# A change to a kernel

A Trainium2 kernel in raw Bass. Each change is traced through the code before it is run; then its result is given, and at the end why.

## The inputs

From the reference program:

~~~python
kernel_name = 'mk_seq_preln_d1_jaxref_r8_549cf1'
_drawn_inputs = setup_inputs
def setup_inputs(seed: int=0):
    np.random.seed(seed)
    _w = jnp.asarray
    def _L0_attn_setup():
        import jax, jax.numpy as jnp
        import numpy as np
        EPS = 1e-05
        HEADS = 16
        DIM_HEAD = 64
        SCALE = DIM_HEAD ** (-0.5)
        def _layernorm(x, g, b):
            mu = jnp.mean(x, axis=-1, keepdims=True)
            var = jnp.var(x, axis=-1, keepdims=True)
            return (x - mu) * jax.lax.rsqrt(var + EPS) * g + b
        key = jax.random.key(seed)
        ks = jax.random.split(key, 4)
        b, n, dim = (2, 256, 128)
        inner = HEADS * DIM_HEAD
        x = jax.random.normal(ks[0], (b, n, dim), dtype=jnp.float32)
        Wq = jax.random.normal(ks[1], (dim, inner), dtype=jnp.float32) * dim ** (-0.5)
        Wkv = jax.random.normal(ks[2], (dim, 2 * DIM_HEAD), dtype=jnp.float32) * dim ** (-0.5)
        Wo = jax.random.normal(ks[3], (inner, dim), dtype=jnp.float32) * inner ** (-0.5)
        return {'x': x, 'ln1_g': jnp.ones((dim,), jnp.float32), 'ln1_b': jnp.zeros((dim,), jnp.float32), 'Wq': Wq, 'Wkv': Wkv, 'Wo': Wo, 'ln2_g': jnp.ones((dim,), jnp.float32), 'ln2_b': jnp.zeros((dim,), jnp.float32)}
    _L0_attn_in = _L0_attn_setup()
    def _L0_ffn_setup():
        import jax, jax.numpy as jnp
        import numpy as np
        H = 128
        F = 512
        E = 8
        TOP_K = 2
        B, S = (1, 256)
        key = jax.random.key(seed)
        k0, k1, k2, k3 = jax.random.split(key, 4)
        hidden_states = jax.random.normal(k0, (B, S, H), dtype=jnp.float32)
        gate_w = jax.random.normal(k1, (E, H), dtype=jnp.float32) * 0.02
        gate_up_w = jax.random.normal(k2, (E, 2 * F, H), dtype=jnp.float32) * 0.02
        down_w = jax.random.normal(k3, (E, H, F), dtype=jnp.float32) * 0.02
        return {'hidden_states': hidden_states, 'gate_w': gate_w, 'gate_up_w': gate_up_w, 'down_w': down_w}
    _L0_ffn_in = _L0_ffn_setup()
    _d = {'L0_attn_x': _L0_attn_in['x'], 'L0_attn_ln1_g': _L0_attn_in['ln1_g'], 'L0_attn_ln1_b': _L0_attn_in['ln1_b'], 'L0_attn_Wq': _L0_attn_in['Wq'], 'L0_attn_Wkv': _L0_attn_in['Wkv'], 'L0_attn_Wo': _L0_attn_in['Wo'], 'L0_attn_ln2_g': _L0_attn_in['ln2_g'], 'L0_attn_ln2_b': _L0_attn_in['ln2_b'], 'L0_ffn_gate_w': _L0_ffn_in['gate_w'], 'L0_ffn_gate_up_w': _L0_ffn_in['gate_up_w'], 'L0_ffn_down_w': _L0_ffn_in['down_w']}
    _x0 = _d['L0_attn_x']
    _d['L0_attn_x'] = jax.random.normal(jax.random.fold_in(jax.random.key(seed), 1), (4, 512, 128), dtype=_x0.dtype)
    del _x0
    return _d
def setup_inputs(seed=0):
    import zlib
    import numpy as np
    out = dict(_drawn_inputs(seed))
    spreads = {'L0_attn_ln1_g': (1.0, 0.2),
     'L0_attn_ln1_b': (0.0, 0.1),
     'L0_attn_ln2_g': (1.0, 0.2),
     'L0_attn_ln2_b': (0.0, 0.1)}
    factors = {'L0_ffn_gate_w': 8.0, 'L0_ffn_gate_up_w': 8.0, 'L0_ffn_down_w': 8.0}
    for name, (base, spread) in spreads.items():
        noise = np.random.default_rng([zlib.crc32(name.encode()), seed]).standard_normal(out[name].shape)
        drawn = base * np.exp(spread * noise) if base else spread * noise
        out[name] = jnp.asarray(drawn.astype(out[name].dtype))
    for name, factor in factors.items():
        out[name] = (out[name] * factor).astype(out[name].dtype)
    return out
~~~

## The kernel

This version passes the check below. Parts that the changes do not touch are left out, as marked.

~~~python
from contextlib import ExitStack
import concourse.bass as bass
from concourse import mybir
F32 = mybir.dt.float32
F32R = mybir.dt.float32r
U32 = mybir.dt.uint32
ALU = mybir.AluOpType
ACT = mybir.ActivationFunctionType
AX_X = mybir.AxisListType.X
P = 128
HEADS = 16
DH = 64
EPS = 1e-5
UH = 8
UP = UH // 2
JT = 4
TOP_K = 2
Q_SLOTS = 10
# ... lines 19 to 22 left out
def attention_schedule(units):
    slots, lead = UH * JT, MAX_LEAD
    placed = []
    def place(slot, order, kind, u, a):
        placed.append((slot, order, (kind, u, a)))
    for n, kind in enumerate(IN_STEPS):
        place(FIRST_V_AT if kind in ("V", "VC") else -1000 + n, 4, kind, 0, 0)
        for b in range(1, units // 2):
            place(2 * slots * (b - 1) + IN_AT[n] + (LATER if b == 1 else 0), 4, kind, b, 0)
    for b in range(units // 2 - 1):
        at, lag = (AFTER_AT, 2) if b < units // 2 - 2 else (LATE_AFTER_AT, 0.25)
        for n, kind in enumerate(AFTER_STEPS):
            place(2 * slots * (b + 1) + at[n], 4, kind, b, 0)
        for n in range(TOP_K * JT if b < units // 2 - 2 else EARLY_SENDS):
            place(2 * slots * (b + 1) + at[AFTER_STEPS.index("PLACE")] + lag * n, 4.5, "SEND", b, n)
    for pair in range(units * UP):
        u, p = divmod(pair, UP)
        at = (-30, -11, *FIRST_Q_AT)[pair] if pair < 4 else 8 * pair - 19 - lead
        place(at, 3, "Q", u, p)
        place(at + 1, 3, "QHI", u, p)
        place(-8 if pair == 1 else at + 1, 4, "QLO", u, p)
        for jt in range(JT):
            place(8 * pair + PV_AT[jt], 2, "PV", u, p * JT + jt)
        place(8 * pair + PV_AT[-1] + 1, 1, "RAW", u, p)
    for n in range(units * slots):
        u, a = divmod(n, slots)
        place(n, 0, "EXP", u, a)
        place(n - 15 if n < 12 else (n - 12) // 2 if n < 32 else n - 16 - lead, 1, "MAX", u, a)
    for n, (head, _) in enumerate(shifts(units)):
        place(FIRST_SHIFT_AT[n] if n < 2 else JT * head - lead + 1, 3, "SHIFT", n, 0)
    for u in range(units):
        after = slots * (u + 1)
        if u < units - 1:
            place(after + SUM_AT[0], 5, "SUM", u, 0)
            place(after + SUM_AT[1], 5, "SUM", u, 1)
            for n, kind in enumerate(RECIP_STEPS):
# ... lines 59 to 65 stand in the diff
            for n, (kind, a) in enumerate(LAST_STEPS):
                place(after + LAST_SUM_AT[1] + 1, 9 + n, kind, u, a)
    return [step for _, _, step in sorted(placed, key=lambda entry: entry[:2])]
MAX_LEAD = 6
IN_STEPS = ("STAT0", "APPLY0", "XT", "XL", "K", "KL", "V", "VC")
IN_AT = (5, 13, 17, 17, 21, 22, 25, 26)
# ... lines 72 to 79 stand in the diff
LAST_SUM_AT = (-7, 4)
LAST_STEPS = (("SUMS", 0), ("SPREAD", 0), ("RECIP", 0), ("GATHER", 0), ("NORM", 0), ("NORM", 1), ("OUT", 0),
              ("NORM", 2), ("OUT", 1), ("NORM", 3), ("OUT", 2), ("OUT", 3))
FIRST_Q_AT = (-3, 3)
# ... lines 84 to 93 left out
ROW = P + 2
# ... lines 95 to 103 left out
def kernel_body(nc, x, ln1_g, ln1_b, wq, wkv, wo, ln2_g, ln2_b, gate_wT, gate_upT, downT,
                              eye, head_rows, sum_rows, low_parts, lower, out):
    NB, S, D = x.shape
    T = NB * S
    TPB = S // P
    E = gate_wT.shape[1]
    F = gate_upT.shape[2] // 2
    FC = F // P
    UNITS = NB * HEADS // UH
    PAIRS = HEADS // 2
    SCALE = float(DH) ** -0.5
    assert D == P and S == 4 * P and JT == TPB and UNITS == 2 * NB
# ... lines 116 to 127 left out
    steps = attention_schedule(UNITS)
# ... lines 129 to 131 left out
    with ExitStack() as whole:
        def sb(stack, name, shape, dt=F32):
            return stack.enter_context(nc.sbuf_tensor(name, shape, dt))
        def ps(stack, name, shape):
            return stack.enter_context(nc.psum_tensor(name, shape, F32))
        def sem(name):
            return whole.enter_context(nc.semaphore(name))
# ... lines 139 to 153 left out
        before = sb(whole, "before", [P, P])
# ... lines 155 to 185 left out
        steps_more = sb(whole, "steps_more", [P, E, JS])
        steps_old = sb(whole, "steps_old", [P, E, JS])
        lengths = sb(whole, "lengths", [P, 2 * E])
        ends = sb(whole, "ends", [P, 2 * E])
# ... lines 190 to 196 stand in the diff
        headsel = sb(whole, "headsel", [P, UP, P], F32R)
        sums = sb(whole, "sums", [P, S])
        spread = sb(whole, "spread", [P, SPREAD])
        rinv = sb(whole, "rinv", [P, SPREAD])
        halves = sb(whole, "halves", [P, 2, SPREAD], F32R)
        rhl = sb(whole, "rhl", [P, S], F32R)
        raw = sb(whole, "raw", [P, RAW_SLOTS, S])
        ao = sb(whole, "ao", [P, 2, S])
        wof = sb(whole, "wof", [P, PAIRS, P])
        q_ps = ps(whole, "q_ps", [P, S])
        pv_ps = ps(whole, "pv_ps", [P, S])
        sum_ps = ps(whole, "sum_ps", [P, S])
        y_ps = ps(whole, "y_ps", [P, S])
        assert (NB - 1) % 2 == 1 and E == EXPERTS and S % SLOT == 0
# ... lines 211 to 241 left out
        w_in = [sem(f"w_in{e}") for e in range(E)]
# ... lines 243 to 253 left out
        def link_pool(pool, ins):
            ins.then_inc(pool_own, 1)
            count["pool"] += 1
            pool.wait_ge(pool_own, count["pool"])
# ... lines 258 to 270 left out
        def ln_rsqrt(pool, twice=False):
# ... lines 272 to 279 left out
            nc.gpsimd.tensor_tensor(offset[:, :], neg_mean[:, :], rstd[:, :], ALU.mult).then_inc(ln_rstd, 1)
        def ln_apply(act, dst, src, tiles=range(TPB)):
# ... lines 282 to 321 left out
        def after_scalar(act, kind, b, bank):
            if b == LB and kind in ("YT", "YADD", "XNORM"):
                return
            if kind == "YT":
                act.wait_ge(y_turned, b + 1)
                nc.scalar.activation(z[:, :, :], bank[:, :].rearrange("p (t d) -> p t d", d=P),
                                     ACT.Copy).then_inc(z_ready, 1)
# ... lines 329 to 336 left out
            if kind == "X3T":
                act.wait_ge(x3_turned, b + 1)
                nc.scalar.activation(x3T[:, :], bank[:, :], ACT.Copy).then_inc(x3T_ready, 1)
                act.wait_ge(x3_ready, b + 1)
                nc.scalar.activation(xr[:, 1, :, 0:P], xr[:, 0, :, 0:P], ACT.Copy).then_inc(x3_copied, 1)
# ... lines 342 to 419 left out
        def after_vector(dve, kind, b, bank):
# ... lines 421 to 429 left out
            if kind == "CHOOSE0":
# ... lines 431 to 433 left out
                nc.vector.tensor_tensor(pr[:, :, :], logits, most[:, :].unsqueeze(2).broadcast_to([P, TPB, E]),
                                        ALU.subtract).then_inc(logit_less, 1)
# ... lines 436 to 548 left out
        def part_ends(dve, n):
            part = slice(n * E, (n + 1) * E)
            other = lengths[:, part].unsqueeze(1).broadcast_to([P, E, E])
            link(dve, nc.vector.tensor_tensor(cmp[:, n, :, :], other, tri[:, :, :], ALU.mult))
            link(dve, nc.vector.tensor_reduce(ends[:, part], cmp[:, n, :, :], AX_X, ALU.add))
            link(dve, nc.vector.tensor_tensor(ends[:, part], ends[:, part], lengths[:, part], ALU.add))
        def set_list(dve, first, count):
            link(dve, nc.vector.tensor_scalar(tile_j[:, 0:count], tile_j[:, 0:count], float(JS - 1), float(SLOT), ALU.min,
                                              ALU.mult))
            link(dve, nc.vector.scalar_tensor_tensor(out=tile_j[:, 0:count], in0=tile_e[:, 0:count], scalar=float(T),
                                                     in1=tile_j[:, 0:count], op0=ALU.mult, op1=ALU.add))
# ... lines 560 to 563 left out
        def list_rest(dve, kind):
            links = [P, REST, 2 * E]
            if kind == "LIST0":
                link(dve, nc.vector.tensor_reduce(more[:, :], steps_more[:, :, :], AX_X, ALU.add))
                link(dve, nc.vector.tensor_tensor(lengths[:, E:2 * E], more[:, :], starts[:, E:2 * E], ALU.subtract))
# ... lines 569 to 571 left out
            if kind == "LIST1":
# ... lines 573 to 575 left out
                link(dve, nc.vector.tensor_tensor(jumps[:, :], lengths[:, :], jumps[:, :], ALU.subtract))
                link(dve, nc.vector.tensor_scalar(second[:, :], tile_e[:, :], float(E) - 0.5, float(-E), ALU.is_gt, ALU.mult))
                link(dve, nc.vector.tensor_tensor(tile_e[:, :], tile_e[:, :], second[:, :], ALU.add))
            if kind == "LIST2":
                link(dve, nc.vector.tensor_tensor(passed[:, :, :], passed[:, :, :],
                                                  jumps[:, :].unsqueeze(1).broadcast_to(links), ALU.mult))
                link(dve, nc.vector.tensor_reduce(tile_j[:, :], passed[:, :, :], AX_X, ALU.add))
                link(dve, nc.vector.tensor_tensor(tile_j[:, :], places[:, :], tile_j[:, :], ALU.subtract))
                link(dve, nc.vector.tensor_tensor(tile_j[:, :], tile_j[:, :], starts[:, 0:1].broadcast_to([P, REST]),
                                                  ALU.add))
            if kind == "LIST3":
                set_list(dve, FIRST_TILES, REST)
# ... lines 588 to 595 stand in the diff
        names = """wkv_in wq_in wo_in ones_set wkv_split wq_split headsel_set
# ... lines 597 to 608 stand in the diff
        vector_heads = [h for h in range(UNITS * UH) if vector_sums(h)]
        vec_sum = sem("vec_sum")
        def sums_done(eng, heads):
            eng.wait_ge(head_sum, sum(h < heads for h in gpsimd_heads))
            if any(h < heads for h in vector_heads):
                eng.wait_ge(vec_sum, sum(h < heads for h in vector_heads))
        def tail_vector(dve, kind, u, a):
            if kind == "RECIP":
                dve.wait_ge(spread_in, 32 * (u + 1))
                link(dve, nc.vector.reciprocal(rinv[:, :], spread[:, :]))
                if u >= 1:
                    dve.wait_ge(rhl_in, 32 * u)
                link(dve, nc.vector.tensor_copy(halves[:, 0, :], rinv[:, :]))
                nc.vector.tensor_tensor(halves[:, 1, :], rinv[:, :], halves[:, 0, :].bitcast(F32),
                                        ALU.subtract).then_inc(recip_done, 1)
            if kind == "NORM":
                k = u * UP + a
# ... lines 626 to 632 stand in the diff
            if kind == "SPREAD":
                sp.wait_ge(sums_copied, u + 1)
                if u >= 1:
                    sp.wait_ge(recip_done, u)
                for half in range(2):
                    sp.dma_start(spread[half * P // 2:(half + 1) * P // 2, :],
                                 sums[half:P:32, :]).then_inc(spread_in, 16)
            if kind == "GATHER":
                sp.wait_ge(recip_done, u + 1)
                if u >= 1:
                    sp.wait_ge(norm_mm, u * UP)
                else:
                    sp.wait_ge(consts_set, 1)
                for part in range(2):
                    sp.dma_start(rhl[part * LOW_ROW:part * LOW_ROW + UH, :].bitcast(F32),
                                 halves[:, part, :].bitcast(F32)).then_inc(rhl_in, 16)
        def tail_scalar(act, kind, u, a):
            if kind == "SUMS":
                act.wait_ge(sum_mm, 2 * (u + 1))
                if u >= 1:
                    act.wait_ge(spread_in, 32 * u)
                nc.scalar.activation(sums[:, :], sum_ps[:, :], ACT.Copy).then_inc(sums_copied, 1)
            if kind == "RAW":
                k = u * UP + a
                act.wait_ge(pv_mm, k + 1)
# ... lines 658 to 663 stand in the diff
                if b >= 1:
                    act.wait_ge(y_turned, b)
# ... lines 666 to 672 stand in the diff
                sums_done(pe, 4 * (k + 1))
                if a == 0 and u >= 1:
                    pe.wait_ge(ao_ready, u * UP)
                for i in range(4):
                    last = nc.tensor.matmul(sum_ps[32 * i:32 * i + 32, :],
                                            sumsel[:, a, :],
                                            psums[:, (4 * k + i) % SUM_SLOTS, :],
                                            start=(a == 0), stop=(a == 1), skip_group_check=True)
                last.then_inc(sum_mm, 1)
            if kind == "NORM":
                k = u * UP + a
                pe.wait_ge(rhl_in, 32 * (u + 1))
                if k >= 1:
                    pe.wait_ge(ao_ready, k)
                nc.tensor.matmul(sum_ps[:, :], headsel[:, a, :], rhl[:, :], start=True,
                                 stop=True).then_inc(norm_mm, 1)
# ... lines 689 to 706 stand in the diff
            xl = sb(att, "xl", [P, 2, S], F32R)
            wqh = sb(att, "wqh", [P, HEADS * DH], F32R)
            wql = sb(att, "wql", [P, HEADS * DH], F32R)
            gcol = sb(att, "gcol", [P, 1])
            bcol = sb(att, "bcol", [P, 1])
            xn = x3
            xnT = z[:, :, :].rearrange("p t d -> p (t d)")
            khh = sb(att, "khh", [P, 2, S], F32R)
            kly = sb(att, "kly", [P, 2, S], F32R)
            v = sb(att, "v", [P, 2, TPB, DH])
            wkh = sb(att, "wkh", [P, P], F32R)
            wkl = sb(att, "wkl", [P, P], F32R)
            wvh = sb(att, "wvh", [P, DH], F32R)
            wvl = sb(att, "wvl", [P, DH], F32R)
            less_max = sb(att, "less_max", [P, 2, 32], F32R)
# ... lines 722 to 728 stand in the diff
            wv_raw = prob[:, 1, 0, P:P + DH]
            hs_raw = raw[:, RAW_SLOTS - 1, :].rearrange("p (u n) -> p u n", n=P)
            max_ps = ps(att, "max_ps", [P, 2, S])
            s_ps = ps(att, "s_ps", [P, 2, S])
# ... lines 733 to 738 left out
            block = att.enter_context(nc.Block())
            @block.sync
            def _(sp):
                sp.dma_start(x1[:, 0:TPB, :], x_t[0]).then_inc(x1_in[0], 16)
                for dst, src in ((ident[:, :], eye), (gcol[:, :], ln1_g.rearrange("(p o) -> p o", o=1)),
                                 (bcol[:, :], ln1_b.rearrange("(p o) -> p o", o=1)),
                                 (sumsel[:, :, :], sum_rows)):
                    sp.dma_start(dst, src).then_inc(consts_in, 16)
# ... lines 747 to 750 left out
                sp.dma_start(wof[:, :, :], wo.rearrange("(c p) n -> p c n", p=P)).then_inc(wo_in, 16)
                for half in range(2):
                    for part in range(2):
                        row = part * LOW_ROW + half * UH // 2
                        sp.dma_start(hs_raw[row:row + UH // 2, :, :],
                                     head_rows[half + 2 * part:P:32, :, :]).then_inc(hs_in, 16)
                for b in range(1, NB):
                    sp.dma_start(x1[:, b * TPB:(b + 1) * TPB, :], x_t[b]).then_inc(x1_in[b], 16)
                for dst, src in ((g2[:, :], ln2_g.partition_broadcast(P)), (b2[:, :], ln2_b.partition_broadcast(P)),
                                 (gw[:, :], gate_wT), (tri[:, :, :], lower)):
                    sp.dma_start(dst, src).then_inc(consts2_in, 16)
                for kind, u, a in steps:
                    tail_sync(sp, kind, u)
                    if kind == "SHIFT":
# ... lines 765 to 768 left out
                        for h in range(0, heads, 2):
                            slot = (head + h) % Q_SLOTS
                            first = (head % 4 + h) * JT
                            sp.dma_start(q_hm[DH:DH + 1, slot:slot + 2, :].bitcast(F32),
                                         mrow[first:first + 2 * JT, u % 2, :].bitcast(F32)).then_inc(mrow_in[u % 2], 16)
                        if u == 0:
                            sp.wait_ge(blank_set, 1)
                        for n in range(4 * u, min(4 * u + 4, FILLS)):
                            sp.dma_start(sorted_rows[n * S:(n + 1) * S, :].rearrange("(p r) c -> p r c", r=TPB),
# ... lines 778 to 785 stand in the diff
                    load_rows(sp, k, xs_early[:, k, :])
            @block.gpsimd
            def _(pool):
                nc.gpsimd.memset(idle_rows.bitcast(F32), 0.0).then_inc(idle_set, 1)
                nc.gpsimd.memset(minus_half[:, :], -0.5).then_inc(half_set, 1)
                pool.wait_ge(half_set, 1)
                def split(raw_ap, high, low, done):
                    link_pool(pool, nc.gpsimd.tensor_scalar(high, raw_ap, 1.0, 1.0, ALU.mult, ALU.mult))
                    nc.gpsimd.tensor_tensor(low, raw_ap, high.bitcast(F32), ALU.subtract).then_inc(done, 1)
                def set_constants(pool):
                    link_pool(pool, nc.gpsimd.memset(blank[:, :, :], 0.0))
                    nc.gpsimd.memset(blank[:, :, P + 1].bitcast(U32), NOWHERE).then_inc(blank_set, 1)
                    link_pool(pool, nc.gpsimd.memset(ones[:, :], 1.0))
                    nc.gpsimd.affine_select(out=before[:, :], in_=ones[:, :], pattern=[[1, P]],
                                            compare_op=ALU.is_gt, fill=0.0, base=0, channel_multiplier=-1)
                    nc.gpsimd.iota(ids[:, :, :, :], pattern=[[S, NB], [T, TOP_K], [1, TPB]], base=0,
# ... lines 802 to 809 left out
                for kind, u, a in steps:
                    if kind == "STAT0":
                        ln_rsqrt(pool, twice=True)
                    if kind == "STAT0" and u == 0:
                        pool.wait_ge(wkv_in, 48)
                        split(wk_raw, wkh[:, :], wkl[:, :], wkv_split)
                        split(wv_raw, wvh[:, :], wvl[:, :], wkv_split)
                        pool.wait_ge(wq_in, 16)
                        for first, end in zip(WQ_PAIRS, WQ_PAIRS[1:]):
                            part = slice(first * P, end * P)
                            split(wq_raw[:, part], wqh[:, part], wql[:, part], wq_split)
                    if kind == "Q":
                        k = u * UP + a
                        pool.wait_ge(q_hi, 2 * (k + 1))
                        slots = slice(2 * k % Q_SLOTS, 2 * k % Q_SLOTS + 2)
                        nc.gpsimd.tensor_scalar(q_hm[0:DH, slots, :], q_hl[0:DH, slots, :].bitcast(F32),
                                                1.0, 1.0, ALU.mult, ALU.mult).then_inc(q_top, 1)
                        if k == 0:
                            link_pool(pool, nc.gpsimd.memset(headsel[:, :, :].bitcast(F32), 0.0))
                            link_pool(pool, nc.gpsimd.memset(rhl[:, :].bitcast(F32), 0.0))
                            pool.wait_ge(hs_in, 64)
                            for part in range(2):
                                held = slice(part * LOW_ROW, part * LOW_ROW + UH)
                                nc.gpsimd.tensor_scalar(headsel[held, :, :], hs_raw[held, :, :], 1.0, 1.0, ALU.mult,
                                                        ALU.mult).then_inc(headsel_set, 1)
                                pool.wait_ge(headsel_set, part + 1)
                            set_constants(pool)
                    if kind == "EXP" and a % JT == JT - 1:
                        head = u * UH + a // JT
                        if not vector_sums(head):
# ... lines 840 to 843 left out
                            nc.gpsimd.tensor_tensor(fold[:, :, :], prob[:, head % 4, 0:2, :],
                                                    prob[:, head % 4, 2:4, :], ALU.add).then_inc(prob_folded, 1)
                            pool.wait_ge(prob_folded, done + 1)
                            if head >= SUM_SLOTS:
# ... lines 848 to 853 stand in the diff
                                                ALU.subtract).then_inc(xl_ready, 1)
                    if (kind, u) == ("YT", 0) or (kind == "VC" and u >= 1):
                        add_offset(pool, u)
                    if kind in AFTER_STEPS:
# ... lines 858 to 861 left out
            def _(dve):
                nc.vector.memset(kly[DH:DH + 1, :, :].bitcast(F32), 1.0).then_inc(ones_set, 1)
                link(dve, nc.vector.memset(less_max[:, :, :].bitcast(F32), 0.0))
                for kind, u, a in steps:
# ... lines 866 to 869 left out
                    if (kind, u) == ("APPLY0", 0):
                        dve.wait_ge(ln_rstd, 1)
                        for t in range(TPB // 2, TPB):
                            last = nc.vector.tensor_scalar(xn[:, t, :], x1[:, t, :], neg_mean[:, t:t + 1],
                                                           rstd[:, t:t + 1], ALU.add, ALU.mult)
                        last.then_inc(xn_ready, 1)
                    if kind == "XT":
# ... lines 877 to 882 left out
                        nc.vector.tensor_scalar(xnT[:, :], q_ps[:, :], gcol[:, :], bcol[:, :], ALU.mult,
                                                ALU.add).then_inc(xnT_sb, 1)
                    if kind == "XL" and b == 0:
                        dve.wait_ge(xh_ready, 1)
                        nc.vector.tensor_tensor(xl[:, 0, :], xnT[:, :], xh[:, 0, :].bitcast(F32),
                                                ALU.subtract).then_inc(xl_ready, 1)
                    if kind == "KL":
                        dve.wait_ge(kh_ready, b + 1)
                        nc.vector.tensor_tensor(kly[0:DH, b % 2, :], k_bank(b)[0:DH, :],
                                                khh[0:DH, b % 2, :].bitcast(F32),
                                                ALU.subtract).then_inc(kl_ready, 1)
                    if kind == "QLO":
                        for hd in range(2):
                            h = 2 * (u * UP + a) + hd
                            dve.wait_ge(q_hi, h + 1)
                            nc.vector.tensor_tensor(q_hl[DH:P, h % Q_SLOTS, :], q_ps[DH * hd:DH * hd + DH, :],
                                                    q_hl[0:DH, h % Q_SLOTS, :].bitcast(F32),
                                                    ALU.subtract).then_inc(q_lo, 1)
# ... lines 901 to 912 left out
                    if kind == "SHIFT":
# ... lines 914 to 918 left out
                        for n in range(P // 32):
                            part = slice(32 * n, 32 * n + 32)
# ... lines 921 to 939 left out
            def _(act):
                for kind, u, a in steps:
# ... lines 942 to 947 left out
                    if kind == "XT":
                        act.wait_ge(xnT_sb, b + 1)
                        if b >= 2:
                            act.wait_ge(q_mm, (b - 1) * PAIRS)
                        nc.scalar.activation(xh[:, b % 2, :], xnT[:, :], ACT.Copy).then_inc(xh_ready, 1)
                    if kind == "K":
                        act.wait_ge(k_mm, b + 1)
                        nc.scalar.activation(khh[:, b % 2, :], k_bank(b)[:, :], ACT.Copy).then_inc(kh_ready, 1)
                    if kind == "VC":
                        act.wait_ge(v_mm, b + 1)
                        nc.scalar.activation(v[:, b % 2, :, :], q_ps[:, 0:TPB * DH].rearrange("p (t d) -> p t d", d=DH),
                                             ACT.Copy).then_inc(v_ready, 1)
                    if kind == "QHI":
# ... lines 961 to 964 left out
                        for hd in range(2):
                            nc.scalar.activation(q_hl[0:DH, (2 * k + hd) % Q_SLOTS, :], q_ps[DH * hd:DH * hd + DH, :],
                                                 ACT.Copy).then_inc(q_hi, 1)
# ... lines 968 to 987 left out
            def _(pe):
# ... lines 989 to 1004 left out
                for kind, u, a in steps:
# ... lines 1006 to 1049 left out
                    if kind == "EXP":
# ... lines 1051 to 1059 left out
                        if a % (2 * JT) == 0:
                            pe.wait_ge(q_top, u * UP + i // 2 + 1)
# ... lines 1062 to 1064 left out
                        slot = k // JT % Q_SLOTS
                        nc.tensor.matmul(s_ps[:, k % 2, :], khh[:, b % 2, keys], q_hl[:, slot, :],
                                         start=True, stop=False)
                        nc.tensor.matmul(s_ps[:, k % 2, :], kly[0:DH + 1, b % 2, keys],
                                         q_hm[0:DH + 1, slot, :],
                                         start=False, stop=True).then_inc(score_mm, 1)
                    if kind == "PV":
                        pair, jt = divmod(a, JT)
                        k = u * UP + pair
# ... lines 1074 to 1082 left out
                                                    stop=(jt == JT - 1))
                        if jt == JT - 1:
                            last.then_inc(pv_mm, 1)
                    if (kind, u, a) == ("SUM", last_unit, 1):
# ... lines 1087 to 1097 stand in the diff
            EOW = 16
            xs_first = sb(moe, "xs_first", [P, FIRST_TILES - EARLY_ROWS, ROW])
            xeh = sb(moe, "xeh", [P, 2, P], F32R)
            xel = sb(moe, "xel", [P, 2, P], F32R)
            xe = sb(moe, "xe", [P, 2, P])
            gl = sb(moe, "gl", [P, 2, F])
            ha = sb(moe, "ha", [P, 2, F])
            ht = sb(moe, "ht", [P, 2, F])
            spare = sb(moe, "spare", [P, 1])
            xs_rest = psums[:, :, :].rearrange("p k c -> p (k c)")[:, 0:REST * ROW].rearrange("p (k c) -> p k c", c=ROW)
            eow = raw[:, :, :].rearrange("p k c -> p (k c)")[:, 0:EOW * P].rearrange("p (k c) -> p k c", c=P)
            part_in = raw_w[:, 0:NB * TOP_K * S].rearrange("p (b n t d) -> p b n t d", b=NB, n=TOP_K, t=TPB)
            gate_ps = ps(moe, "gate_ps", [P, 2, F])
            up_ps = ps(moe, "up_ps", [P, 2, F])
# ... lines 1112 to 1114 left out
            def down_ps(k):
                return (y_ps if k >= TWO_BANKS and k % 2 else sum_ps)[:, 0:P]
            bank = y_ps
# ... lines 1118 to 1121 left out
            names = """wh_ready wd_in xt_mm xeh_ready xel_ready gate_mm up_mm gelu_done ha_ready ht_mm ht_ready
                eow_ready out_ready out_sent wl_ready wl_pool""".split()
# ... lines 1124 to 1132 left out
            ROW_SENDS = range(SEND_AT, SEND_AT + TOP_K * TPB * 2 // 3 + 1)
# ... lines 1134 to 1137 left out
            def results_due(k):
                due = 0
                for turn in range(3, k + 1):
                    step = 1
                    if turn in ROW_SENDS:
                        step = 0
                    elif turn >= ROW_SENDS.stop:
                        step = 1 + (turn - ROW_SENDS.stop) % 2
# ... lines 1146 to 1148 left out
            def low_gate_up(eng, e, done):
                eng.wait_ge(wh_ready, e + 1)
                cols = slice(e * GU, (e + 1) * GU)
                eng.tensor_tensor(wl[:, cols], raw_w[:, cols], wh[:, cols].bitcast(F32), ALU.subtract).then_inc(done, 1)
            def low_gate_up_pieces(pool, e):
                pool.wait_ge(wh_ready, e + 1)
                for n in range(2):
                    cols = slice(e * GU + n * F, e * GU + (n + 1) * F)
                    nc.gpsimd.tensor_tensor(wl[:, cols], raw_w[:, cols], wh[:, cols].bitcast(F32),
                                            ALU.subtract).then_inc(wl_pool, 1)
# ... lines 1159 to 1230 left out
            def _(dve):
                def x_low(k):
# ... lines 1233 to 1235 left out
                    nc.vector.tensor_tensor(xel[:, k % 2, :], xt_ps[:, :], xeh[:, k % 2, :].bitcast(F32),
                                            ALU.subtract).then_inc(xel_ready, 1)
                def hidden(k):
# ... lines 1239 to 1242 left out
                    nc.vector.tensor_tensor(ha[:, k % 2, :], up_ps[:, k % 2, :], gl[:, k % 2, :],
                                            ALU.mult).then_inc(ha_ready, 1)
                def weigh(k):
# ... lines 1246 to 1248 left out
                    nc.vector.tensor_scalar(eow[:, k % EOW, :], down_ps(k), rows(k)[:, P:P + 1], None,
                                            ALU.mult).then_inc(eow_ready, 1)
# ... lines 1251 to 1279 left out
            def _(act):
                def high_weights(e):
                    gate_up = slice(e * GU, (e + 1) * GU)
                    act.wait_ge(w_in[e], 16)
                    nc.scalar.activation(wh[:, gate_up], raw_w[:, gate_up], ACT.Copy).then_inc(wh_ready, 1)
                def x_high(k):
# ... lines 1286 to 1288 left out
                    nc.scalar.activation((xe if k < RAW_TILES else xeh)[:, k % 2, :], xt_ps[:, :],
                                         ACT.Copy).then_inc(xeh_ready, 1)
# ... lines 1291 to 1295 left out
                def take_turned(k):
# ... lines 1297 to 1299 left out
                    nc.scalar.activation(ht[:, k % 2, :], ht_ps[:, :], ACT.Copy).then_inc(ht_ready, 1)
# ... lines 1301 to 1334 left out
            def _(pe):
                def turn_in(k):
                    if k == 0:
                        pe.wait_ge(raw_ready, UNITS * UP)
# ... lines 1339 to 1353 left out
                def turn_hidden(k):
# ... lines 1355 to 1357 left out
                    for c in range(FC):
                        part = slice(c * P, (c + 1) * P)
                        last = nc.tensor.transpose(ht_ps[:, part], ha[:, k % 2, part], ident[:, :])
                    last.then_inc(ht_mm, 1)
                def down(k):
# ... lines 1363 to 1365 left out
                    else:
                        pe.wait_ge(ao_ready, UNITS * UP)
# ... lines 1368 to 1383 left out
                def up(k):
                    if k >= 2:
                        pe.wait_ge(ha_ready, k - 1)
                    times(up_ps[:, k % 2, :], k, F).then_inc(up_mm, 1)
# ... lines 1388 to 1394 left out
                for e in range(E):
                    pe.wait_ge(w_in[e], 16)
# ... lines 1397 to 1402 left out
                tail_tensor(pe, "NORM", last_unit, 0)
                gate(2)
                tail_tensor(pe, "NORM", last_unit, 1)
                tail_tensor(pe, "OUT", last_unit, 0)
                tail_tensor(pe, "NORM", last_unit, 2)
                turn_hidden(0)
                tail_tensor(pe, "OUT", last_unit, 1)
                tail_tensor(pe, "NORM", last_unit, 3)
                up(2)
                tail_tensor(pe, "OUT", last_unit, 2)
                tail_tensor(pe, "OUT", last_unit, 3)
# ... lines 1414 to 1443 left out
        for part in range(2):
# ... lines 1445 to 1464 left out
    data = {
        "x": plain("L0_attn_x"), "ln1_g": plain("L0_attn_ln1_g"), "ln1_b": plain("L0_attn_ln1_b"),
        "wq": plain("L0_attn_Wq"), "wkv": plain("L0_attn_Wkv"), "wo": plain("L0_attn_Wo"),
        "ln2_g": plain("L0_attn_ln2_g"), "ln2_b": plain("L0_attn_ln2_b"),
        "gate_wT": turned("L0_ffn_gate_w", 1, 0), "gate_upT": turned("L0_ffn_gate_up_w", 0, 2, 1),
        "downT": turned("L0_ffn_down_w", 0, 2, 1), **constants(),
# ... lines 1471 to 1480 left out
~~~

## The check

Each version is built for the chip and then run in the instruction-level simulator with its race detector on. The run must end, and the outputs must be finite and agree with the reference within bounds. A version can fail by a data race, a semaphore race, a deadlock, NaN or inf, wrong values, a read of memory that it has not written, or a refusal by the build. The simulator fills memory that was never written with NaN and refuses most reads of bytes that still belong to an earlier tile.

## Change 1, to the kernel above

~~~diff
--- before.py
+++ after.py
@@ -59,7 +59,10 @@
                 place(after + RECIP_AT[n], 5, kind, u, 0)
             for c in range(UP):
                 place(after + NORM_AT[c], 5, "NORM", u, c)
-                place(after + NORM_AT[c] + OUT_LAG, 5, "OUT", u, c)
+                if u < SPLIT_UNITS:
+                    place(after + HIGH_AT[c], 5, "HIGH", u, c)
+                    place(after + LOW_AT[c], 5, "LOW", u, c)
+                place(after + OUT_AT[c], 5, "OUT", u, c)
         else:
             for c, at in enumerate(LAST_SUM_AT):
                 place(after + at, 6, "SUM", u, c)
@@ -72,8 +75,13 @@
 AFTER_AT = (29, 30, 33, 45, 51, 52, 54, 54, 55, 57, 58, 60, 61, 63, 65, 67, 69, 84, 88, 92, 95)
 LATE_AFTER_AT = (29, 30, 33, 40, 45, 47, 48, 48, 49, 50, 52, 53, 54, 54.5, 55, 55, 56, 58, 59, 60, 61)
 PV_AT = (6, 8, 9, 11)
-NORM_AT = (14, 17, 19, 22)
-OUT_LAG = 5
+NORM_AT = (14, 16, 19, 21)
+HIGH_AT = (15, 17, 20, 22)
+LOW_AT = (18, 18, 22, 22)
+OUT_AT = (21, 23, 25, 27)
+HL_SLOTS = 3
+FIRST_WEIGHTS = 4
+SPLIT_UNITS = 6
 RECIP_STEPS = ("SUMS", "SPREAD", "RECIP", "GATHER")
 RECIP_AT = (6, 6, 9, 9)
 SUM_AT = (-7, 5)
@@ -190,7 +198,6 @@
         starts = sb(whole, "starts", [P, 2 * E + 1])
         jumps = sb(whole, "jumps", [P, 2 * E])
         second = sb(whole, "second", [P, REST])
-        raw_w = sb(whole, "raw_w", [P, E * 2 * F])
         xs_early = sb(whole, "xs_early", [P, EARLY_ROWS, ROW])
         psums = sb(whole, "psums", [P, SUM_SLOTS, S])
         sumsel = sb(whole, "sumsel", [P, 3, 32])
@@ -588,8 +595,8 @@
         tile_expert = []
         def load_expert(pe, k):
             tile_expert.append(pe.value_load(tile_at[0:1, 0, k:k + 1], min_val=0, max_val=E - 1))
-        def load_gate_up(sp, e):
-            sp.dma_start(raw_w[:, e * 2 * F:(e + 1) * 2 * F], gate_upT[e]).then_inc(w_in[e], 16)
+        def load_gate_up(sp, e, dst):
+            sp.dma_start(dst, gate_upT[e]).then_inc(w_in[e], 16)
         def load_rows(sp, k, dst):
             at = sp.value_load(tile_at[0:1, 1, k:k + 1], min_val=0, max_val=(E + 1) * T - SLOT)
             sp.dma_start(dst, sorted_rows[bass.ds(at, SLOT), :]).then_inc(xs_in[tile_in(k)], 16)
@@ -597,12 +604,12 @@
             x_turned xnT_sb xh_ready xl_ready k_mm kh_ready kl_ready v_mm v_ready
             q_mm q_hi q_lo q_top max_mm max_done mrow_ready score_mm exp_done
             pv_mm raw_ready prob_folded head_sum sum_mm recip_done norm_mm ao_ready
-            out_mm sums_copied spread_in rhl_in hs_in""".split()
+            out_mm sums_copied spread_in rhl_in hs_in ah_ready al_ready wo_split""".split()
         (wkv_in, wq_in, wo_in, ones_set, wkv_split, wq_split, headsel_set,
          x_turned, xnT_sb, xh_ready, xl_ready, k_mm, kh_ready, kl_ready, v_mm, v_ready,
          q_mm, q_hi, q_lo, q_top, max_mm, max_done, mrow_ready, score_mm, exp_done,
          pv_mm, raw_ready, prob_folded, head_sum, sum_mm, recip_done, norm_mm, ao_ready,
-         out_mm, sums_copied, spread_in, rhl_in, hs_in) = [sem(n) for n in names]
+         out_mm, sums_copied, spread_in, rhl_in, hs_in, ah_ready, al_ready, wo_split) = [sem(n) for n in names]
         def vector_sums(head):
             return head // UH == last_unit and head % UH in VECTOR_HEADS
         gpsimd_heads = [h for h in range(UNITS * UH) if not vector_sums(h)]
@@ -626,7 +633,10 @@
                 dve.wait_ge(norm_mm, k + 1)
                 dve.wait_ge(raw_ready, k + 1)
                 if k >= 2:
-                    dve.wait_ge(out_mm, k - 1)
+                    if k - 2 < SPLIT_UNITS * UP:
+                        dve.wait_ge(al_ready, k - 1)
+                    else:
+                        dve.wait_ge(out_mm, k - 1)
                 nc.vector.tensor_tensor(ao[:, k % 2, :], sum_ps[:, :], raw[:, k % RAW_SLOTS, :],
                                         ALU.mult).then_inc(ao_ready, 1)
         def tail_sync(sp, kind, u):
@@ -658,6 +668,13 @@
                 if k >= RAW_SLOTS:
                     act.wait_ge(ao_ready, k - RAW_SLOTS + 1)
                 nc.scalar.activation(raw[:, k % RAW_SLOTS, :], pv_ps[:, :], ACT.Copy).then_inc(raw_ready, 1)
+            if kind == "HIGH":
+                k = u * UP + a
+                act.wait_ge(ao_ready, k + 1)
+                if k >= HL_SLOTS:
+                    act.wait_ge(out_mm, k - HL_SLOTS + 1)
+                nc.scalar.activation(hl[:, 0, k % HL_SLOTS, :], ao[:, k % 2, :],
+                                     ACT.Copy).then_inc(ah_ready, 1)
             if kind == "OUT" and (u * UP + a) % PAIRS == PAIRS - 1:
                 b = (u * UP + a) // PAIRS
                 act.wait_ge(out_mm, PAIRS * (b + 1))
@@ -666,7 +683,7 @@
                 if b >= 1:
                     act.wait_ge(logit_mm, b)
                 nc.scalar.activation(yT[:, :], y_ps[:, :], ACT.Copy).then_inc(y_ready, 1)
-        def tail_tensor(pe, kind, u, a):
+        def tail_tensor(pe, kind, u, a, split=None):
             b = u // 2
             if kind == "SUM":
                 k = 2 * u + a
@@ -689,18 +706,37 @@
             if kind == "OUT":
                 k = u * UP + a
                 c = k % PAIRS
-                pe.wait_ge(ao_ready, k + 1)
+                woh, wol, hl = split or (None, None, None)
                 if k == 0:
                     pe.wait_ge(wo_in, 16)
                 if c == 0 and b >= 1:
                     pe.wait_ge(y_ready, b)
-                nc.tensor.matmul(y_ps[:, :], wof[:, c, :], ao[:, k % 2, :], start=c == 0,
-                                 stop=c == PAIRS - 1).then_inc(out_mm, 1)
+                slot = k % HL_SLOTS
+                if u >= SPLIT_UNITS:
+                    pe.wait_ge(ao_ready, k + 1)
+                    nc.tensor.matmul(y_ps[:, :], wof[:, c, :], ao[:, k % 2, :], start=c == 0,
+                                     stop=c == PAIRS - 1).then_inc(out_mm, 1)
+                else:
+                    pe.wait_ge(wo_split, min(k, PAIRS - 1) + 1)
+                    pe.wait_ge(ah_ready, k + 1)
+                    nc.tensor.matmul(y_ps[:, :], woh[:, c, :], hl[:, 0, slot, :], start=c == 0, stop=False)
+                    nc.tensor.matmul(y_ps[:, :], wol[:, c, :], hl[:, 0, slot, :], start=False, stop=False)
+                    pe.wait_ge(al_ready, k + 1)
+                    nc.tensor.matmul(y_ps[:, :], woh[:, c, :], hl[:, 1, slot, :], start=False,
+                                     stop=c == PAIRS - 1).then_inc(out_mm, 1)
         last_pv = max(n for n, step in enumerate(steps) if step[0] == "PV")
-        tail_steps = [step for step in steps[last_pv:] if step[0] in ("RAW", *RECIP_STEPS, "NORM", "OUT")]
+        tail_steps = [step for step in steps[last_pv:] if step[0] in ("RAW", *RECIP_STEPS, "NORM", "HIGH", "LOW", "OUT")]
         assert all(step in tail_steps or step[0] in ("PV", "SUM") for step in steps[last_pv:])
         steps = [step for step in steps if step not in tail_steps]
         with ExitStack() as att:
+            GU = 2 * F
+            raw_first = sb(att, "raw_first", [P, FIRST_WEIGHTS * GU])
+            with ExitStack() as split_units:
+                woh = sb(split_units, "woh", [P, PAIRS, P], F32R)
+                hl = sb(split_units, "hl", [P, 2, HL_SLOTS, S], F32R)
+            raw_late = sb(att, "raw_late", [P, (E - FIRST_WEIGHTS) * GU])
+            wol = sb(att, "wol", [P, PAIRS, P], F32R)
+            assert PAIRS * P + 2 * HL_SLOTS * S == (E - FIRST_WEIGHTS) * GU
             q_hl = sb(att, "q_hl", [P, Q_SLOTS, S], F32R)
             q_hm = sb(att, "q_hm", [P, Q_SLOTS, S], F32R)
             xh = sb(att, "xh", [P, 2, S], F32R)
@@ -722,7 +758,7 @@
             mrow = sb(att, "mrow", [32, 2, P], F32R)
             prob = sb(att, "prob", [P, 4, JT, S])
             fold = sb(att, "fold", [P, 2, S])
-            blank = raw_w[:, 0:TPB * ROW].rearrange("p (t c) -> p t c", c=ROW)
+            blank = raw_first[:, 0:TPB * ROW].rearrange("p (t c) -> p t c", c=ROW)
             idle_rows = q_hm[:, Q_SLOTS - 1, :]
             wq_raw = prob[:, 0, 0:2, :].rearrange("p a s -> p (a s)")
             wk_raw = prob[:, 1, 0, 0:P]
@@ -778,8 +814,12 @@
                                          blank[:, :, :]).then_inc(rows_filled, 16)
                     if kind == "V" and u == NB - 1:
                         sp.wait_ge(rows_filled, 16 * FILLS)
-                        for e in range(E):
-                            load_gate_up(sp, e)
+                        for e in range(FIRST_WEIGHTS):
+                            load_gate_up(sp, e, raw_first[:, e * GU:(e + 1) * GU])
+                    if (kind, u, a) == ("OUT", SPLIT_UNITS - 1, UP - 1):
+                        sp.wait_ge(out_mm, SPLIT_UNITS * UP)
+                        for n in range(E - FIRST_WEIGHTS):
+                            load_gate_up(sp, FIRST_WEIGHTS + n, raw_late[:, n * GU:(n + 1) * GU])
                 sp.wait_ge(tiles_ready, 1)
                 sp.wait_ge(rows_sent, 16 * TOP_K * TPB * (LB - 1))
                 for k in range(EARLY_ROWS):
@@ -848,6 +888,23 @@
                                 pool.wait_ge(sum_mm, (head - SUM_SLOTS) // 4 + 1)
                             nc.gpsimd.tensor_tensor(psums[:, head % SUM_SLOTS, :], fold[:, 0, :], fold[:, 1, :],
                                                     ALU.add).then_inc(head_sum, 1)
+                        if 2 <= head < 2 + PAIRS:
+                            if head == 2:
+                                pool.wait_ge(wo_in, 16)
+                            part = head - 2
+                            link_pool(pool, nc.gpsimd.tensor_scalar(woh[:, part, :], wof[:, part, :], 1.0, 1.0, ALU.mult,
+                                                                    ALU.mult))
+                            nc.gpsimd.tensor_tensor(wol[:, part, :], wof[:, part, :], woh[:, part, :].bitcast(F32),
+                                                    ALU.subtract).then_inc(wo_split, 1)
+                    if kind == "LOW":
+                        k = u * UP + a
+                        slot = k % HL_SLOTS
+                        if k >= HL_SLOTS:
+                            pool.wait_ge(out_mm, k - HL_SLOTS + 1)
+                        pool.wait_ge(ao_ready, k + 1)
+                        pool.wait_ge(ah_ready, k + 1)
+                        nc.gpsimd.tensor_tensor(hl[:, 1, slot, :], ao[:, k % 2, :], hl[:, 0, slot, :].bitcast(F32),
+                                                ALU.subtract).then_inc(al_ready, 1)
                     if kind == "XL" and u >= 1:
                         pool.wait_ge(xh_ready, u + 1)
                         nc.gpsimd.tensor_tensor(xl[:, u % 2, :], xnT[:, :], xh[:, u % 2, :].bitcast(F32),
@@ -1087,11 +1144,12 @@
                         pe.wait_ge(tiles_ready, 1)
                         for k in range(OPEN):
                             load_expert(pe, k)
-                    tail_tensor(pe, kind, u, a)
+                    tail_tensor(pe, kind, u, a, (woh, wol, hl))
                     if kind in AFTER_STEPS:
                         after_tensor(pe, kind, u, q_ps)
         with ExitStack() as moe:
             GU, DN = 2 * F, FC * P
+            raw_w = sb(moe, "raw_w", [P, E * GU])
             wh = sb(moe, "wh", [P, E * GU], F32R)
             wl = sb(moe, "wl", [P, E * GU], F32R)
             wd = sb(moe, "wd", [P, E * DN])
~~~

### Trace

1. Hunks in order.
 - Schedule: OUT moves to OUT_AT, NORM_AT becomes (14,16,19,21), and HIGH and LOW steps are placed for u < SPLIT_UNITS = 6.
 - `raw_w` leaves `whole`.
 - `load_gate_up` takes `dst`.
 - Three semaphores are added: `ah_ready`, `al_ready`, `wo_split`.
 - DVE NORM waits on `al_ready` or `out_mm`.
 - ACT HIGH writes `hl[:,0]`.
 - PE OUT issues three float32r matmuls in units 0 to 5 and one fp32 matmul in units 6 and 7.
 - `att` gets `raw_first`, `woh` and `hl` (released), `raw_late` over them, and `wol`.
 - `blank` moves to `raw_first`.
 - Sync loads experts 4..7 after OUT(5,3).
 - Pool splits `wof` and does LOW.
 - `moe` allocates `raw_w` first.

2. Memory overlay. `woh` is 8*128 = 1024 floats and `hl` is 2*3*512 = 3072, so 4096 together. `raw_late` is 4*1024 = 4096. `raw_first` (4096) plus `raw_late` gives the 8192 floats of `raw_w`, which is the first allocation of `moe`. With stack-like allocation, expert e sits at the same offset under both names. `wol` adds 4 KiB to `att`; the total cannot be formed from the printed lines.

3. Can the late weight DMA overwrite live `woh` or `hl`? Sync does `sp.wait_ge(out_mm, SPLIT_UNITS * UP)`, which is 24. `out_mm` is raised by the third matmul of each OUT. PE matmuls complete in program order, so at 24 every read of `woh` and `hl` is over. The HIGH and LOW writes for k <= 23 precede those matmuls through `ah_ready` and `al_ready`. `wol` is outside the overlay. `blank` is covered by `sp.wait_ge(rows_filled, 16 * FILLS)`.

4. Who writes `woh` and `wol` before use? Pool, at the EXP ends of heads 2..9, parts 0..7, the last near slot 39. OUT(0,0) is at 32+21 = 53 and waits `wo_split` >= 1; k=7 waits 8. `link_pool` orders the `woh` write before its read in the subtraction. The operands are SBUF, so they are legal for Pool. `wo_in` is waited at head 2.

5. `hl` slots. HIGH(3) uses slot 0 and waits `out_mm` >= 1; LOW(3) waits the same. Both reuse slot 0 only after OUT(0) finished. A middle trip, k=10, uses slot 1 and waits `out_mm` >= 8, so OUT(7) is done. The last, k=23, uses slot 2 and waits 21. LOW also waits `ah_ready` k+1, so it reads a finished high part.

6. `ao` slots. For k=2, NORM waits `al_ready` >= 1, raised by LOW(0). LOW(0) waited on HIGH(0), so both readers of `ao[:,0]` are done. For k=24 and 25 the wait is `al_ready` 23 and 24. From k=26 it is `out_mm` >= k-1, which covers the fp32 matmul that reads `ao` directly. No data race.

7. Can the steps progress in units 0 to 5? Relative to `after`:
 - NORM(2) at 19 needs LOW(0) at 18.
 - NORM(3) at 21 needs LOW(1) at 18.
 - HIGH(3) and LOW(3) at 22 need OUT(0) at 21.
 - OUT(0..3) at 21, 23, 25, 27 need LOW at 18, 18, 22, 22.

 Every wait points backwards in the common step order, so these units cannot lock through these waits.

8. Now unit 6, which has no LOW. `after` = 224. NORM is at 238, 240, 243, 245 and OUT at 245, 247, 249, 251. DVE NORM(6,2) is k=26 and runs `dve.wait_ge(out_mm, k - 1)`, so `out_mm` >= 25. That is OUT(6,0), at 245, two slots later. The wait points forward. Before the change OUT(6,0) was at 224+14+5 = 243, the same slot as NORM(6,2) and placed earlier by the stable sort, so it pointed backwards.

9. Does the forward wait alone lock PE? At 245, OUT(6,0) and NORM(6,3) both have order 5. The loop over `c` places OUT(6,0) first. PE's NORM(6,3) needs `ao_ready` >= 27, the result DVE is withholding, but it comes after OUT(6,0). Those two alone still progress.
 Next, NORM(6,3), k=27, is at 245 and waits `out_mm` >= 26, which is OUT(6,1) at 247. PE reaches it after its own NORM(6,3), whose need (NORM(6,2)) is met by then. So the pair survives if nothing between needs DVE.

10. What lies between? MAX ends at 255-22 = 233, Q at 223 and QLO at 224, so these do not matter. The AFTER steps of batch b = units//2-2 = 2 use LATE_AFTER_AT from 192: entries 10 and 11 fall at 244 and 245, entries 12 to 15 at 246, 246.5, 247 and 247, all with order 4. DVE, held at (243,5), cannot run entries 10 and 11 until PE passes them. Held again at (245,5), it cannot run 12 to 15 until PE has passed those and reached (247,5).

11. Do PE or ACT need DVE inside those windows? AFTER_STEPS and most of `after_vector` and `after_tensor` are left out, so the exact kinds at entries 10 to 15 cannot be named. The printed parts show a chain through several engines: YT turned by PE, X3T copied by ACT, logits, CHOOSE0 on DVE raising `logit_less`, a `before` triangle beside PLACE, then SENDs. If any PE entry among 12 to 15 waits for a DVE entry among 12 to 15, or entry 11 for entry 10, PE never reaches the OUT that DVE awaits.
 ACT is a second route: if it waits for a held DVE step it stops its EXPs, and PE's score matmuls use only two `s_ps` banks, so PE could stop too. A routing chain packed at one slot or less per entry leaves little room to avoid both.

12. RAW in the window: RAW(7,1) at 244 waits `ao_ready` >= 30-RAW_SLOTS. The four slots needed by `eow` give at most 26, already reached by NORM(6,1) at 240. Adds nothing.

13. Unit 7 runs in the tail. NORM(7,0), k=28, waits `out_mm` >= 27, OUT(6,2) at 249, inside `att`. PE's printed tail issues OUT(7,0) before NORM(7,2), so that part keeps order. Sync at OUT(5,3), slot 219, waits on earlier PE work only.

14. Weighing. Buffer reuse, overlay and new operands close on `out_mm`, `al_ready`, `ah_ready`, `wo_split` and `rows_filled`. The fault that stands out is the forward wait in unit 6: NORM at 243 and 245 against OUT at 245 and 247, across six steps of batch 2's routing. The closing dependency is in unprinted lines, so it is likely and not certain. The forecast is that DVE waits on `out_mm` 25 or 26 while PE waits, directly or through ACT, on a later DVE routing step, and the run stops there.

Verdict before the run: it deadlocks (chance of passing: 33 in 100).

### Result

The version read memory that it had not written, or went out of bounds.

~~~text
RuntimeError: Attempt to read data for sbuf tensor raw_w (id: 95) accessed memory that's potentially conflicting with
  - raw_first (line 142, 
~~~

## Trying a fix

The message, cut after "line 142,", says that a read through `raw_w` (id 95) met bytes that belong to `raw_first`. The change takes `raw_w` out of `whole`. `load_gate_up` now fills `raw_first` and `raw_late`, both closed with `att`, and `raw_w = sb(moe, "raw_w", [P, E * GU])` is a new tensor that nothing fills. `high_weights` reads `raw_w` after `w_in[e]`; the check refuses this although the offsets agree. Experts 4 to 7, loaded under `raw_late`, carry the same slip. A repair can write and read all eight experts through one tensor alive in both phases. Left-out lines likely use `raw_w` too, so its name and full width stay. It goes back into `whole`, its second half laid over the released `woh` and `hl`.

~~~diff
--- before.py
+++ after.py
@@ -199,4 +199,9 @@
         jumps = sb(whole, "jumps", [P, 2 * E])
         second = sb(whole, "second", [P, REST])
+        with ExitStack() as split_units:
+            sb(split_units, "first_half", [P, FIRST_WEIGHTS * 2 * F])
+            woh = sb(split_units, "woh", [P, PAIRS, P], F32R)
+            hl = sb(split_units, "hl", [P, 2, HL_SLOTS, S], F32R)
+        raw_w = sb(whole, "raw_w", [P, E * 2 * F])
         xs_early = sb(whole, "xs_early", [P, EARLY_ROWS, ROW])
         psums = sb(whole, "psums", [P, SUM_SLOTS, S])
@@ -731,9 +736,6 @@
         with ExitStack() as att:
             GU = 2 * F
-            raw_first = sb(att, "raw_first", [P, FIRST_WEIGHTS * GU])
-            with ExitStack() as split_units:
-                woh = sb(split_units, "woh", [P, PAIRS, P], F32R)
-                hl = sb(split_units, "hl", [P, 2, HL_SLOTS, S], F32R)
-            raw_late = sb(att, "raw_late", [P, (E - FIRST_WEIGHTS) * GU])
+            raw_first = raw_w[:, 0:FIRST_WEIGHTS * GU]
+            raw_late = raw_w[:, FIRST_WEIGHTS * GU:E * GU]
             wol = sb(att, "wol", [P, PAIRS, P], F32R)
             assert PAIRS * P + 2 * HL_SLOTS * S == (E - FIRST_WEIGHTS) * GU
@@ -1150,5 +1152,4 @@
         with ExitStack() as moe:
             GU, DN = 2 * F, FC * P
-            raw_w = sb(moe, "raw_w", [P, E * GU])
             wh = sb(moe, "wh", [P, E * GU], F32R)
             wl = sb(moe, "wl", [P, E * GU], F32R)
~~~

Loads and reads of all eight experts now share `raw_w`. The placeholder takes 4096 floats, `woh` and `hl` 4096 more, and `raw_w` 8192 over them, so neither phase grows. The wait for `out_mm` 24 still guards the second half. New risk: the first half of `raw_w` is written while `woh` and `hl` are in use, which needs ownership kept by byte. ACT reached expert reads after its attention steps, so the forecast deadlock is unlikely; later faults may remain. Chance of passing: 77 in 100.

The patched version passed the check.

The run bears out the cause: loads and expert reads share one `raw_w`, and no waiting was added. If the offsets agreed before, as inferred, the program still moves the same data in the same order, so the patch satisfies the check's rule of ownership and mends nothing that a chip would meet. It gives up nothing of the early and late loads; `woh` and `hl` still share its second half. "Nothing fills" may be too wide: `part_in` is a view of `raw_w` that left-out lines may fill; what holds is that no weight load fills `raw_w` in the failing version. That ACT had reached the expert reads, and that left-out lines use `raw_w`, were guesses. The patched version was not run on a chip.

## Why change 1 failed

The rule comes from the check: most reads of bytes that still belong to an earlier tile are refused, so an equal address is not enough to make one tensor's data readable through another. Before the change a single `raw_w` in `whole` took the loads and served the reads, so the question never arose.

On a chip the failing version likely reads the right bytes: `w_in[e]` orders load and read, and the sizes match. Only the checker objects, provided the offsets coincide as the overlap with `raw_first` suggests; not run.

The trace in hindsight. Step 2 went wrong. It had the decisive fact, "expert e sits at the same offset under both names", and treated equal address as enough. It never asked through which tensor the bytes had been written. Step 14 repeats the slip when it counts the overlay as closed: the semaphores it names order the accesses, but do not make bytes of `raw_first` readable through `raw_w`.

Steps 8 to 11 count the slots correctly: NORM(6,2) at 243 does wait for OUT(6,0) at 245. Step 11 then turned the forward wait into a likely lock through a dependency it could not name, and step 14 made that the forecast. The patched version leaves `OUT_AT`, `NORM_AT` and the `out_mm` wait alone, and it ends, so that wait does not lock in the simulated run and the forecast fault was not one. The slot, semaphore and overlay counts of steps 3 to 7 stand.

To carry over. When a change moves a buffer into a later scope and fills it through differently named tensors at the same address, check for each read that the bytes were written through the tensor being read or a view of it; matching offsets do not satisfy this simulator.
